# A change to a kernel

A Trainium2 kernel in raw Bass. Each change is traced through the code before it is run; then its result is given, and at the end why.

## The inputs

The reference program's inputs, by name, type and shape:

~~~text
x: float32 [16, 128, 256]
ctx_2048: float32 [16, 128, 256]
mask_BxSxS2_ff0: float32 [16, 128, 128]
g_xattn: float32 [4]
g_ffn: float32 [4]
L0_xattn_Wq: float32 [512, 256]
L0_xattn_Wk: float32 [256, 64]
L0_xattn_Wv: float32 [256, 64]
L0_xattn_Wsk: float32 [256, 64]
L0_xattn_Wsv: float32 [256, 64]
L0_xattn_Wo: float32 [256, 256]
L0_ffn_router_w: float32 [8, 256]
L0_ffn_w1: float32 [8, 256, 128]
L0_ffn_w2: float32 [8, 256, 128]
L0_ffn_w3: float32 [8, 128, 256]
L1_xattn_gamma: float32 []
L1_ffn_gate_w: float32 [8, 256]
L1_ffn_expert_w: float32 [8, 256, 256]
L1_ffn_expert_b: float32 [8, 256]
L2_xattn_wq: float32 [256, 256]
L2_xattn_bq: float32 [256]
L2_xattn_wk: float32 [256, 256]
L2_xattn_bk: float32 [256]
L2_xattn_wv: float32 [256, 256]
L2_xattn_bv: float32 [256]
L2_xattn_wo: float32 [256, 256]
L2_xattn_bo: float32 [256]
L2_ffn_factors: float32 [8, 256, 256]
L2_ffn_bias: float32 [256]
L3_ffn_w12: float32 [8, 256, 256]
L3_ffn_w3: float32 [8, 256, 128]
L3_ffn_router_w: float32 [8, 256]
L3_ffn_expert_bias: float32 [8]
L3_ffn_sw1: float32 [1024, 256]
L3_ffn_sw2: float32 [1024, 256]
L3_ffn_sw3: float32 [256, 1024]
~~~

## The kernel

This version passes the check below. Parts that the changes do not touch are left out, as marked.

~~~python
import numpy as np
from contextlib import ExitStack
import concourse.bass as bass
from concourse import mybir
F32 = mybir.dt.float32
BF16 = mybir.dt.bfloat16
F32R = mybir.dt.float32r
U32 = mybir.dt.uint32
ALU = mybir.AluOpType
ACT = mybir.ActivationFunctionType
AX = mybir.AxisListType
NB = 16
T = 128
C = 256
NC = C // 128
# ... lines 16 to 29 left out
    def __init__(self, sem, per, credit=0, base=0):
        self.sem, self.per, self.credit = sem, per, base + credit
        self.given = credit
    def at(self, item, k):
        return item * self.per + (k + self.credit)
def bass_program(nc, a, out, n_stages=8):
    ctx = ExitStack()
    with ctx:
        def sb(name, shape, dt=F32):
            return ctx.enter_context(nc.sbuf_tensor(name, shape, dt))
# ... lines 40 to 43 left out
        psum = ctx.enter_context(nc.psum_tensor("psum", [128, 8 * 512], F32))
        def bank(n, k=1):
            return psum[:, 512 * n:512 * (n + k)]
        x = sb("x", [128, NB, C])
        ident = sb("ident", [128, 128])
# ... lines 49 to 65 left out
        w_attn = sb("w_attn", [128, 2560])
# ... lines 67 to 74 left out
        PT = sb("PT", [128, 12 * 512])
# ... lines 76 to 87 left out
        rden = sb("rden", [128, 512])
        bc_sb = sb("bc_sb", [128, 512])
# ... lines 90 to 93 left out
        tail = arena[:, 10240:]
# ... lines 95 to 117 left out
        wk = sb("wk", [128, 2, 2])
# ... lines 119 to 122 left out
        sil = sb("sil", [128, 2, 2 * T])
# ... lines 124 to 128 left out
        v2 = tail[:, 0:768].rearrange("p (s l m w) -> p s l m w", s=2, l=2, m=4)
        ones2 = tail[:, 768:816]
# ... lines 131 to 134 left out
        mxr2 = sb("mxr2", [128, 2, 8])
        mxp2 = sb("mxp2", [128, 2, 3, 8], BF16)
        gg = sb("gg", [128, 1])
        cnat = sb("cnat", [128, 2, C])
# ... lines 139 to 148 stand in the diff
        wsc = sb("wsc", [128, 4, 2, 2])
        diag = staging[:, 1024:1536].rearrange("p (n m) -> p n m", n=4)
        onesf = sb("onesf", [128, 128])
        qsc = sb("qsc", [128, 2, 4])
        qt_f = sb("qt_f", [128, C])
        qx = sb("qx", [128, C], BF16)
        qxT = sb("qxT", [128, NC, T], BF16)
        q_tmp = sb("q_tmp", [128, C])
# ... lines 157 to 163 stand in the diff
        mx4 = sb("mx4", [128, 16])
        mxr4 = sb("mxr4", [128, 16])
        mxp4 = sb("mxp4", [128, 3, 16], BF16)
# ... lines 167 to 171 left out
        qoT = sb("qoT", [128, NC, T], BF16)
        def over(at, name, shape, dt=F32):
# ... lines 174 to 177 left out
        xnTh = over(q_f_at, "xnTh", [128, 2, NC, 2 * T], F32R)
        xnTl = over(arena_at + 4 * (10240 + 2880), "xnTl", [128, 2, NC, 2 * T], F32R)
# ... lines 180 to 183 left out
        hTh = over(xparts_at, "hTh", [128, 4, 2 * T], F32R)
        hTl = over(cparts_at, "hTl", [128, 4, 2 * T], F32R)
        hTf = over(rden_at, "hTf", [128, 4, 2 * T])
# ... lines 187 to 191 left out
        mskp = sb("mskp", [128, 2, 2, 2, T], F32R)
        ident_r = sb("ident_r", [128, 128], F32R)
# ... lines 194 to 222 left out
        stage_flags(0, [
            ("ctx_loaded0", 16, 0), ("ctx_loaded1", 16, 0),
            ("stats", 1, 0), ("mv", 1, 0), ("veps", 1, 0), ("rstd", 1, 0), ("xn", 1, 0), ("xnT_psum", 1, 0), ("xnT", 1, 0),
            ("qkv_psum", 1, 0), ("qkv", 2, 0), ("parts", 8, 0), ("kT_psum", 1, 0), ("qT_psum", 2, 0), ("qkT", 3, 0),
            ("sq", 6, 0), ("mx", 6, 0), ("mparts", 4, 0), ("mxT_psum", 1, 0), ("mxT", 1, 0),
            ("st", 6, 0), ("p", 6, 2), ("pv", 1, 0), ("pvc", 1, 0), ("pvT", 1, 0), ("rden", 1, 0), ("on", 1, 0), ("oT_psum", 1, 0), ("oT", 1, 0), ("y", 1, 0)])
# ... lines 229 to 244 left out
        stage_flags(2, LN + [("parts", 5, 0), ("q_stored0", 16, 0), ("q_stored1", 16, 0), ("q_loaded0", 96, 0), ("q_loaded1", 96, 0),
                             ("k_loaded0", 96, 0), ("k_loaded1", 96, 0), ("v_loaded0", 16, 0), ("v_loaded1", 16, 0), ("v", 1, 0),
                             ("sq", 4, 0), ("mx", 4, 0), ("mparts", 4, 0), ("mxT_psum", 1, 0), ("mxT", 1, 0), ("st", 4, 0), ("p", 4, 2),
# ... lines 248 to 255 stand in the diff
        ff_flags(7)
        ends[0] = (x_done.sem, NB)
        for s in (1, 3, 5, 7):
# ... lines 259 to 282 left out
        def ln_apply(s, dve, b, i4, out_):
            F = lambda n: f[s, n]
            dve.wait_ge(F("rstd").sem, F("rstd").at(b, 1))
            nc.vector.tensor_scalar(out_, x[:, b], mv[:, i4, 0:1], rstd[:, i4], ALU.subtract, ALU.mult).then_inc(F("xn").sem, 1)
        def rstd_step(st, pool):
            F = lambda n: f[st, n]
            def rs(b, s):
                pool.wait_ge(F("mv").sem, F("mv").at(b, 1))
                plain(pool)
                nc.gpsimd.tensor_scalar(veps[:, s], mv[:, s, 1:2], EPS_LN, None, ALU.add).then_inc(F("veps").sem, 1)
# ... lines 293 to 301 left out
        def split3(V, eng, src, dst, res, fl, item, k0=0):
# ... lines 303 to 324 left out
        def s0_dve(dve):
            F = lambda n: f[0, n]
            V = nc.vector
            def wait(n, b, k):
                dve.wait_ge(F(n).sem, F(n).at(b, k))
            def split(b, s):
# ... lines 331 to 335 left out
                V.tensor_copy(qp(0, 3), qv.unsqueeze(2).to_broadcast([128, H0, 3, D0])).then_inc(P.sem, 1)
# ... lines 337 to 347 left out
                V.tensor_copy(qp(1, 2), rv.unsqueeze(2).to_broadcast([128, H0, 2, D0])).then_inc(P.sem, 1)
# ... lines 349 to 361 left out
            def normalise(p):
                wait("pvT", p, 1)
                pv = bank(3).rearrange("p (m w) -> p m w", w=32)
                V.reciprocal(rden[:, 0:32].rearrange("p (m u) -> p m u", u=2), pv[:, :, 16:18]).then_inc(F("rden").sem, 1)
                wait("rden", p, 1)
                V.tensor_tensor(o_n[:].rearrange("p q h -> p (q h)").rearrange("p (m u d) -> p m u d", u=2, d=D0),
                                pv[:, :, 0:16].rearrange("p m (u d) -> p m u d", u=2),
                                rden[:, 0:32].rearrange("p (m u) -> p m u", u=2).unsqueeze(3).to_broadcast([128, 16, 2, D0]), ALU.mult).then_inc(F("on").sem, 1)
            def update(p):
                wait("y", p, 1)
                V.scalar_tensor_tensor(x[:, p], bank(2)[:, 0:C], gates[:, 0:1], x[:, p], ALU.mult, ALU.add).then_inc(x_done.sem, 1)
# ... lines 373 to 377 left out
            def body(p, b, n, s, turn, turn_b):
                if n is not None:
                    ln_stats(0, dve, n, None, 1 - s)
                for k, (qb, j, m) in enumerate(FILLS_Q):
                    w = 2 * KEYS_Q[qb][1]
                    wait("sq", b, k + 1)
                    src = bank(4 + 2 * (k % 2), 2).rearrange("p (e c) -> p e c", e=2)[:, :, 0:m * w].rearrange("p e (j w) -> p e j w", w=w)
                    V.tensor_reduce(mx0[:, qb, j:j + m].rearrange("p j e -> p e j"), src, axis=AX.X, op=ALU.max, negate=True).then_inc(F("mx").sem, 1)
                wait("mx", b, 6)
# ... lines 387 to 389 left out
                wait("mxT_psum", b, 1)
                V.tensor_copy(mxq0[0:96, :], bank(2).bitcast(BF16)[0:96, 0:128]).then_inc(F("mxT").sem, 1)
# ... lines 392 to 401 left out
        def s0_act(act):
            F = lambda n: f[0, n]
            A = nc.scalar
            def wait(n, b, k):
                act.wait_ge(F(n).sem, F(n).at(b, k))
            def copy_xnT(b, s):
                wait("xnT_psum", b, 1)
                A.copy(xnT[:, s, :, 0:T], bank(0)[:, 0:C].rearrange("p (c t) -> p c t", c=NC)).then_inc(F("xnT").sem, 1)
            def copy_qkv(b, s):
                wait("qkv_psum", b, 1)
                A.activation(q_f[:, s], bank(0)[:, 128:384], ACT.Copy, scale=float(D0) ** -0.5).then_inc(F("qkv").sem, 1)
                A.copy(kv_f[:, s], bank(0).rearrange("p (c k) -> p c k", c=4)[:, 0:4:3, :]).then_inc(F("qkv").sem, 1)
            def copy_values(p):
                wait("pv", p, 1)
                A.copy(bc_sb[:].rearrange("p (g b q) -> p b g q", b=NQB, g=G0), bank(3).rearrange("p (b g q) -> p b g q", b=NQB, g=G0)).then_inc(F("pvc").sem, 1)
            def copy_o(p):
                wait("oT_psum", p, 1)
                A.copy(oT0[:], bank(2)[:, C:2 * C].rearrange("p (c t) -> p c t", c=NC)).then_inc(F("oT").sem, 1)
# ... lines 420 to 422 left out
            def body(p, b, n, s, turn, turn_b):
                wait("kT_psum", b, 1)
                A.copy(kT0[:], bank(1).bitcast(BF16).rearrange("p (j c t) -> p j c t", j=4, c=2)).then_inc(F("qkT").sem, 1)
                for k in range(2):
                    wait("qT_psum", b, k + 1)
                    src = bank(1 + (k + 1) % 2).bitcast(BF16).rearrange("p (j g b q) -> p j b g q", j=2, g=G0, b=NQB)
                    A.copy(qT0[:, 2 * k], src[:, 0])
                    A.copy(qT0[:, 2 * k + 1], src[:, 1]).then_inc(F("qkT").sem, 1)
# ... lines 431 to 434 left out
                for k in range(6):
                    wait("st", b, k + 1)
                    A.activation(PT[:, 1024 * k:1024 * (k + 1)], bank(4 + 2 * (k % 2), 2), ACT.Exp).then_inc(F("p").sem, 1)
# ... lines 438 to 442 left out
        def s0_pe(pe):
            F = lambda n: f[0, n]
            MM = nc.tensor.matmul
            def wait(n, b, k):
                pe.wait_ge(F(n).sem, F(n).at(b, k))
# ... lines 448 to 460 left out
            def values(b, s, blocks, halves=(0, 1)):
                ptv = PT[:].rearrange("p (k e j r) -> p k e j r", k=6, e=2, j=4)
# ... lines 463 to 471 left out
                if blocks[-1] == NQB - 1 and halves[-1] == 1:
                    t.then_inc(F("pv").sem, 1)
            def transpose_values(p):
                wait("pvc", p, 1)
                for g in range(G0):
                    t = nc.tensor.transpose(bank(3)[:, 128 * g:128 * (g + 1)], bc_sb[:, 128 * g:128 * (g + 1)], ident[:])
                t.then_inc(F("pvT").sem, 1)
            def transpose_o(p):
                wait("on", p, 1)
# ... lines 481 to 498 left out
            def body(p, b, n, s, turn, turn_b):
# ... lines 500 to 509 left out
                for k in range(2):
# ... lines 511 to 521 left out
                    t.then_inc(F("qT_psum").sem, 1)
# ... lines 523 to 525 left out
                for k, (qb, j0, m) in enumerate(FILLS_Q):
# ... lines 527 to 529 left out
                    else:
                        wait("mx", b, k - 1)
# ... lines 532 to 543 left out
                    t.then_inc(F("sq").sem, 1)
# ... lines 545 to 548 left out
                nc.tensor.transpose(bank(2).bitcast(BF16)[0:96, 0:128], mxp0[:].rearrange("p a r -> p (a r)"), identb[:]).then_inc(F("mxT_psum").sem, 1)
                if n is not None:
                    transpose_xn(n, 1 - s)
                wait("mxT", b, 1)
                for k, (qb, c) in enumerate(FILLS_T):
                    if k < 2:
                        wait("mx", b, 5 + k)
# ... lines 556 to 570 left out
                    t.then_inc(F("st").sem, 1)
# ... lines 572 to 594 left out
        def quant(dve, src, dst, sc, tmp, fl, item, k0, amax_done=False):
# ... lines 596 to 598 left out
            V.tensor_reduce(sc[:, 0:1], src, axis=AX.X, op=ALU.max, apply_absolute_value=True).then_inc(fl.sem, 1)
            settle(1)
            V.tensor_scalar(sc[:, 1:2], sc[:, 0:1], 1.0 / 127.0, 1e-8, ALU.mult, ALU.max).then_inc(fl.sem, 1)
            settle(2)
            V.reciprocal(sc[:, 2:3], sc[:, 1:2]).then_inc(fl.sem, 1)
            settle(3)
            V.tensor_scalar(tmp, src, sc[:, 2:3], 127.0, ALU.mult, ALU.min).then_inc(fl.sem, 1)
            settle(4)
            V.tensor_scalar(tmp, tmp, -127.0, MAGIC, ALU.max, ALU.add).then_inc(fl.sem, 1)
# ... lines 608 to 612 left out
        def s4_weight_quant(dve, n):
# ... lines 614 to 620 left out
            nc.vector.tensor_scalar(diag[:, n], ident[:], wsc[:, n].rearrange("p a b -> p (a b)")[:, 1:2], None, ALU.mult).then_inc(wprep.sem, 1)
# ... lines 622 to 665 left out
        def ff_front_act(st, act, p, s):
            F = lambda n: f[st, n]
            act.wait_ge(F("xnT_psum").sem, F("xnT_psum").at(p, 1))
            nc.scalar.copy(xnT[:, s], bank(0).rearrange("p (c t) -> p c t", c=NC)).then_inc(F("xnT").sem, 1)
            if st != 5:
                nc.scalar.copy(xnTh[:, s], bank(0).rearrange("p (c t) -> p c t", c=NC)).then_inc(F("xnTh").sem, 1)
# ... lines 672 to 756 left out
        def glu_pe(st, pe):
            F = lambda n: f[st, n]
            MM = nc.tensor.matmul
# ... lines 760 to 810 left out
        def glu_act(st, act):
            F = lambda n: f[st, n]
            units, when = {1: 8, 7: 16}[st], WHEN[st]
            def high(b, i):
                act.wait_ge(F("h").sem, F("h").at(b, i + 1))
                nc.scalar.copy(hTh[:, i % 4], hTf[:, i % 4]).then_inc(F("hh").sem, 1)
# ... lines 817 to 844 left out
        def glu_dve(st, dve):
# ... lines 846 to 848 left out
            def multiply(b, j):
                dve.wait_ge(F("silu").sem, F("silu").at(b, j + 1))
                dve.wait_ge(F("y").sem, F("y").at(b, j - 3))
                V.tensor_tensor(hTf[:, j % 4], sil[:, j % 2], bank(2 + j % 2)[:, 256:512], ALU.mult).then_inc(F("h").sem, 1)
# ... lines 853 to 860 left out
            def add(b, s, i):
# ... lines 862 to 903 left out
            def add_shared(p):
                dve.wait_ge(F("y").sem, F("y").at(p, units))
                dve.wait_ge(F("acc").sem, F("acc").at(p, 8))
                V.scalar_tensor_tensor(x[:, bass.ds(2 * p, 2)], bank(6).rearrange("p (u c) -> p u c", u=2), gates[:, 7:8], x[:, bass.ds(2 * p, 2)],
                                       ALU.mult, ALU.add).then_inc(F("acc").sem, 1)
# ... lines 909 to 919 left out
        def s3_pe(pe):
            F = lambda n: f[3, n]
            MM = nc.tensor.matmul
# ... lines 923 to 947 left out
        def s3_act(act):
# ... lines 949 to 951 left out
            def first():
                for j in range(4):
                    if j == 1:
                        front(0, 0)
                    nc.scalar.copy(w3h[:, :, 512 * j:512 * (j + 1)], w3e[:, :, 512 * j:512 * (j + 1)]).then_inc(w3_high, 1)
            pipeline(act, first, lambda p, b, n, s, turn, turn_b: front(n, 1 - s) if n is not None else None, lambda p, s: None, n_items=NB // 2)
        def s3_dve(dve):
# ... lines 959 to 971 left out
            def body(p, b, n, s, turn, turn_b):
# ... lines 973 to 976 left out
                for j in range(4):
                    dve.wait_ge(F("y").sem, F("y").at(b, j + 1))
                    for e in range(2):
                        for u in range(2):
# ... lines 981 to 983 left out
                            nc.vector.scalar_tensor_tensor(x[:, 2 * b + u], bank(2 + 2 * (j % 2) + u)[:, C * e:C * (e + 1)], cw[:, s, u, 2 * j + e:2 * j + e + 1],
                                                           x[:, 2 * b + u], ALU.mult, ALU.add).then_inc(acc.sem, 1)
# ... lines 986 to 1010 left out
        def s5_dve(dve):
# ... lines 1012 to 1016 left out
            def body(p, b, n, s, turn, turn_b):
                xs = x[:, bass.ds(2 * b, 2)]
                V.tensor_tensor(xs, xs, fb[:].unsqueeze(1).to_broadcast([128, 2, C]), ALU.add).then_inc(F("bias").sem, 1)
# ... lines 1020 to 1024 left out
                V.scalar_tensor_tensor(xs, bank(2 + s).rearrange("p (u c) -> p u c", u=2), gs5[:], xs, ALU.mult, ALU.add).then_inc(F("acc").sem, 1)
# ... lines 1026 to 1054 left out
                    sp.wait_ge(F("st").sem, F("st").at(b, 4))
# ... lines 1056 to 1059 left out
        def s2_pool(pool):
# ... lines 1061 to 1063 left out
            def lay(b, s, turn, wait=True):
                pool.wait_ge(F(f"v_loaded{s}").sem, F(f"v_loaded{s}").at(turn, 16))
                plain(pool)
                if wait:
                    pool.wait_ge(F("pv").sem, F("pv").at(b, -1))
# ... lines 1069 to 1072 left out
            P.memset(tail[:, 0:816], 0.0).then_inc(v2_ready, 1)
# ... lines 1074 to 1090 left out
        def s2_dve(dve):
            F = lambda n: f[2, n]
            V = nc.vector
            def wait(n, b, k):
                dve.wait_ge(F(n).sem, F(n).at(b, k))
# ... lines 1096 to 1101 left out
            def finish(p):
                wait("pv", p, 1)
                V.reciprocal(bc_sb[:, 0:C], bank(3)[:, C:2 * C]).then_inc(F("rden").sem, 1)
                wait("rden", p, 1)
                V.scalar_tensor_tensor(q_tmp[:], bank(3)[:, 0:C], gg[:], bc_sb[:, 0:C], ALU.mult, ALU.mult).then_inc(F("on").sem, 1)
                wait("on", p, 1)
                V.tensor_tensor(x[:, p], x[:, p], q_tmp[:], ALU.add).then_inc(x_done.sem, 1)
# ... lines 1109 to 1115 left out
            def body(p, b, n, s, turn, turn_b):
                if n is not None:
                    ln_stats(2, dve, n, None, s)
                for k in range(4):
                    wait("sq", b, k + 1)
                    V.tensor_reduce(mx2[:, k // 2, 4 * (k % 2):4 * (k % 2) + 4], bank(4 + 2 * (k % 2), 2).rearrange("p (h l) -> p h l", h=4),
                                    axis=AX.X, op=ALU.max, negate=True).then_inc(F("mx").sem, 1)
                wait("mx", b, 4)
                split3(V, dve, mx2[:], lambda n: mxp2[:, :, n], mxr2[:], F("mparts"), b)
                wait("mxT_psum", b, 1)
                V.tensor_copy(mxq2[0:24, :], bank(1).bitcast(BF16)[0:24, 0:256]).then_inc(F("mxT").sem, 1)
# ... lines 1127 to 1131 left out
        def s2_act(act):
            F = lambda n: f[2, n]
            def body(p, b, n, s, turn, turn_b):
                for k in range(4):
                    act.wait_ge(F("st").sem, F("st").at(b, k + 1))
                    nc.scalar.activation(PT[:, 1024 * k:1024 * (k + 1)], bank(4 + 2 * (k % 2), 2), ACT.Exp, scale=0.25).then_inc(F("p").sem, 1)
            pipeline(act, lambda: None, body, lambda p, s: None, ahead=2)
        def s2_pe(pe):
            F = lambda n: f[2, n]
            MM = nc.tensor.matmul
            def wait(n, b, k):
                pe.wait_ge(F(n).sem, F(n).at(b, k))
            def values(b, s, parts):
                ptv = PT[:, 0:4096].rearrange("p (m e l q) -> p m e l q", m=4, e=2, l=2)
# ... lines 1146 to 1157 left out
                if parts[-1] == 3:
                    t.then_inc(F("pv").sem, 1)
            def body(p, b, n, s, turn, turn_b):
                wait(f"q_loaded{s}", turn_b, 96)
                wait(f"k_loaded{s}", turn_b, 96)
                for k in range(4):
                    if k < 2:
                        wait("p", b, k - 1)
                    else:
                        wait("mx", b, k - 1)
                    qt, h0 = k // 2, 4 * (k % 2)
                    for h in range(4):
                        t = MM(bank(4 + 2 * (k % 2), 2)[:, 256 * h:256 * (h + 1)], qop[:, s, h0 + h, 128 * qt:128 * (qt + 1)], kop[:, s, h0 + h], start=True, stop=True)
                    t.then_inc(F("sq").sem, 1)
# ... lines 1172 to 1175 left out
                wait("mparts", b, 4)
# ... lines 1177 to 1179 left out
                t.then_inc(F("mxT_psum").sem, 1)
                if p is not None:
                    values(p, 1 - s, range(3, 4))
                wait("mxT", b, 1)
                for k in range(4):
                    if k < 2:
                        wait("mx", b, 3 + k)
                    else:
                        wait("p", b, k - 1)
                    for j in range(2):
                        h = 2 * k + j
                        for lt in range(2):
                            o = bank(4 + 2 * (k % 2) + j)[:, 256 * lt:256 * (lt + 1)]
                            MM(o, sel2[:, h], mxq2[:], start=True, stop=False)
                            t = MM(o, kop[:, s, h, 128 * lt:128 * (lt + 1)], qop[:, s, h], start=False, stop=True)
                    t.then_inc(F("st").sem, 1)
            pipeline(pe, lambda: pe.wait_ge(v2_ready, 2), body, lambda p, s: values(p, s, range(4)), ahead=2)
        def s4_sp(sp):
            F = lambda n: f[4, n]
            def load(b, s):
                sp.dma_start(ctxT[:, s], a["ctxT"][:, b]).then_inc(F(f"ctx_loaded{s}").sem, 16)
                sp.dma_start(msk[:, s, 0], a["mask"][:, b]).then_inc(F(f"msk_loaded{s}").sem, 16)
                sp.dma_start(msk[:, s, 1], a["maskT"][:, b]).then_inc(F(f"msk_loaded{s}").sem, 16)
# ... lines 1203 to 1210 left out
        def s4_pool(pool):
            F = lambda n: f[4, n]
            P = nc.gpsimd
            rs = rstd_step(4, pool)
            def split(b, s, turn, wait=True):
# ... lines 1216 to 1222 stand in the diff
                P.tensor_tensor(mskp[:, s, :, 1], msk[:, s], mskp[:, s, :, 0].bitcast(F32), ALU.subtract).then_inc(F("msk").sem, 1)
            rs(0, 0)
            split(0, 0, 0, False)
# ... lines 1226 to 1231 left out
        def s4_dve(dve):
            F = lambda n: f[4, n]
            V = nc.vector
            def wait(n, b, k):
                dve.wait_ge(F(n).sem, F(n).at(b, k))
            def quantise(b, s):
                ln_apply(4, dve, b, s, xn[:, s, 0])
                wait("xn", b, 1)
                quant(dve, xn[:, s, 0], qx[:], qsc[:, s], qt_f[:], F("quant"), b, 0)
            def scale(b, s):
# ... lines 1242 to 1263 stand in the diff
                if n is not None:
                    wait("qdve", n, 3)
                wait("y", p, 1)
                fin = F("fin")
                V.scalar_tensor_tensor(q_tmp[:], bank(3)[:, 0:C], osc[:, 1:2], rows4[:, 4], ALU.mult, ALU.mult).then_inc(fin.sem, 1)
                wait("fin", p, 1)
                V.tensor_tensor(q_tmp[:], q_tmp[:], rows4[:, 2], ALU.add).then_inc(fin.sem, 1)
                wait("fin", p, 2)
                V.tensor_tensor(x[:, p], x[:, p], q_tmp[:], ALU.add).then_inc(x_done.sem, 1)
            def first():
                ln_stats(4, dve, 0, None, 0)
                quantise(0, 0)
                scale(0, 0)
# ... lines 1277 to 1284 stand in the diff
                if n is not None:
                    quantise(n, 1 - s)
                wait("mxT_psum", b, 1)
                V.tensor_copy(mxq4[0:48, :], bank(2).bitcast(BF16)[0:48, 0:128]).then_inc(F("mxT").sem, 1)
# ... lines 1289 to 1298 left out
        def s4_act(act):
            F = lambda n: f[4, n]
            A = nc.scalar
            def wait(n, b, k):
                act.wait_ge(F(n).sem, F(n).at(b, k))
            def copy_x(b):
                wait("xT_psum", b, 1)
# ... lines 1306 to 1312 stand in the diff
                A.copy(qT4[:, s], bank(0).rearrange("p (g t) -> p g t", g=4)).then_inc(F("qT").sem, 1)
            def copy_o(p):
                wait("oT_psum", p, 1)
                A.copy(qoT[:], bank(3).bitcast(BF16)[:, 512:768].rearrange("p (c t) -> p c t", c=2)).then_inc(F("oT").sem, 1)
            def first():
                copy_x(0)
                copy_k(0, 0)
# ... lines 1320 to 1331 stand in the diff
                if n is not None:
                    copy_k(n, 1 - s)
                if p is not None:
                    copy_o(p)
# ... lines 1336 to 1338 left out
        def s4_pe(pe):
            F = lambda n: f[4, n]
            MM = nc.tensor.matmul
            def wait(n, b, k):
                pe.wait_ge(F(n).sem, F(n).at(b, k))
            def transpose_x(b):
                wait("quant", b, 6)
                for c in range(2):
                    t = nc.tensor.transpose(bank(0).bitcast(BF16)[:, 128 * c:128 * (c + 1)], qx[:, 128 * c:128 * (c + 1)], identb[:])
                t.then_inc(F("xT_psum").sem, 1)
            def project(b, s, turn):
                wait(f"ctx_loaded{s}", turn, 16)
                for c in range(2):
                    MM(bank(1)[:, C:2 * C], ctxT[:, s, c], wvT[:, c], start=(c == 0), stop=(c == 1))
                wait("xT", b, 1)
# ... lines 1354 to 1360 stand in the diff
            def transpose_q(b):
                wait("qdve", b, 3)
                qv = qpad[:].rearrange("p h d -> p (h d)")
# ... lines 1364 to 1372 stand in the diff
                plain(pe)
# ... lines 1374 to 1386 stand in the diff
                for c in range(2):
                    t = nc.tensor.transpose(bank(3).bitcast(BF16)[:, 512 + 128 * c:512 + 128 * (c + 1)], qo[:, 128 * c:128 * (c + 1)], identb[:])
                t.then_inc(F("oT_psum").sem, 1)
            def output(p):
                wait("oT", p, 1)
                for c in range(2):
                    t = MM(bank(3)[:, 0:C], qoT[:, c], qwT[:, 1, c], start=(c == 0), stop=(c == 1))
# ... lines 1394 to 1396 left out
                project(0, 0, 0)
                transpose_q(0)
            def body(p, b, n, s, turn, turn_b):
# ... lines 1400 to 1436 stand in the diff
                    transpose_o(p)
                if n is not None:
                    transpose_q(n)
# ... lines 1440 to 1469 left out
        def s6_dve(dve):
# ... lines 1471 to 1477 left out
            def body(p, b, n, s, turn, turn_b):
# ... lines 1479 to 1484 left out
                nc.vector.scalar_tensor_tensor(x[:, b], bank(4 + s)[:, 0:C], gates[:, 3:4], x[:, b], ALU.mult, ALU.add).then_inc(x_done.sem, 1)
            pipeline(dve, first, body, lambda p, s: None, ahead=2)
        def s6_act(act):
            F = lambda n: f[6, n]
            with act.Fori(0, NB // 2) as i:
                for s in range(2):
                    b = i * 2 + s
                    act.wait_ge(F("s_psum").sem, F("s_psum").at(b, 1))
                    nc.scalar.activation(sgm[:, s], bank(2 + s).rearrange("p (n m) -> p n m", n=2), ACT.Sigmoid, scale=float(T) ** -0.5).then_inc(F("s").sem, 1)
                    act.wait_ge(F(f"w7_raw{s}").sem, F(f"w7_raw{s}").at(i, 16))
                    nc.scalar.copy(w7h[:, bass.ds(b * W7C, W7C)], w7_raw[:, s]).then_inc(F("w7_high").sem, 1)
        def s6_pe(pe):
            F = lambda n: f[6, n]
            MM = nc.tensor.matmul
# ... lines 1499 to 1538 left out
        def _(sp):
# ... lines 1540 to 1550 left out
            sp.dma_start(rows4[:, 0:3], a["rows4"]).then_inc(loaded_later, 16)
# ... lines 1552 to 1556 left out
            if n_stages > 2:
                s2_sp(sp)
                sp.dma_start(wkT, a["wkT"]).then_inc(w_loaded[3], 16)
                sp.dma_start(wvT, a["wvT"]).then_inc(w_loaded[3], 16)
                sp.dma_start(sel4, a["sel4"].bitcast(BF16)).then_inc(w_loaded[3], 16)
# ... lines 1562 to 1579 left out
        def _(act):
# ... lines 1581 to 1585 left out
            A = nc.scalar
            A.activation(gates[:, 0:8], gates[:, 0:8], ACT.Tanh).then_inc(gates_ready, 1)
            for s in range(2):
                A.copy(q_parts[:, s, :, 48:64], q_const[:].rearrange("p (h r) -> p h r", h=H0))
                A.copy(k_parts[:, s, :, :, 48:64], k_const[:].rearrange("p (c h r) -> p c h r", c=2, h=HK0)).then_inc(gates_ready, 1)
# ... lines 1591 to 1600 left out
        def _(dve):
# ... lines 1602 to 1623 left out
            V.tensor_tensor(gg[:], gates[:, 1:2], gates[:, 8:9], ALU.mult).then_inc(G.sem, 1)
# ... lines 1625 to 1639 left out
            if n_stages > 4:
                stage_over(dve, 4)
                V.tensor_copy(ident_r[:], ident[:]).then_inc(G.sem, 1)
                dve.wait_ge(G.sem, 2)
                dve.wait_ge(v4_ready, 2)
                s4_dve(dve)
            if n_stages > 5:
                stage_over(dve, 5)
                V.tensor_scalar(fb[:], fb[:], gates[:, 6:7], None, ALU.mult).then_inc(G.sem, 1)
# ... lines 1649 to 1657 left out
        def _(pool):
# ... lines 1659 to 1677 left out
            for s in range(1 if n_stages > 2 else 0, n_stages):
# ... lines 1679 to 1681 left out
                elif s == 4:
# ... lines 1683 to 1686 left out
                    for k in range(1, 8):
                        pool.wait_ge(fsum_ready, k)
                        P.tensor_tensor(fsum, fsum, fv[:, k], ALU.add).then_inc(fsum_ready, 1)
                else:
                    pool_stage(s, pool)
# ... lines 1692 to 1700 stand in the diff
            pe.wait_ge(prep_w.sem, 1)
            give(pe, [(1, "y")])
            s0_pe(pe)
# ... lines 1704 to 1721 left out
def layouts(inp):
    def bf16(v):
        u = np.ascontiguousarray(v, np.float32).view(np.uint32).astype(np.uint64)
# ... lines 1725 to 1727 left out
    def chunks(w):
        return np.ascontiguousarray(w.reshape(NC, 128, -1).transpose(1, 0, 2))
# ... lines 1730 to 1755 left out
    slopes = np.power(np.float32(2.0), -8.0 * np.arange(H0, dtype=np.float32) / H0).astype(np.float32)
    qc = np.zeros((128, H0, R0), np.float32)
    rest = slopes.copy()
    for part in range(3):
        p = back(bf16(rest))
        qc[:, :, 48 + part] = p.reshape(HK0, G0).T.reshape(-1)
        rest = rest - p
    kc = np.zeros((128, 2, HK0, R0), np.float32)
    kc[:, :, :, 48:51] = (np.arange(T) - 64)[:, None, None, None]
    d["q_const"], d["k_const"] = bf16(qc[:, :, 48:].reshape(128, -1)), bf16(kc[..., 48:].reshape(128, -1))
    def units(gate, value, down):
        up = np.stack([gate, value], 2).reshape(-1, NC, 128, 2, 128).transpose(2, 0, 1, 3, 4)
        return up.reshape(128, -1), down.transpose(1, 0, 2).reshape(128, -1)
    up, down = units(inp["L0_ffn_w1"], inp["L0_ffn_w2"], inp["L0_ffn_w3"])
    d["w13"] = np.ascontiguousarray(np.concatenate([up, down, chunks(inp["L1_ffn_expert_w"].transpose(2, 0, 1).reshape(C, -1)).reshape(128, -1)], 1))
    w12 = inp["L3_ffn_w12"].transpose(0, 2, 1)
    s1, s2 = (inp[n].reshape(8, 128, C).transpose(0, 2, 1) for n in ("L3_ffn_sw1", "L3_ffn_sw2"))
    down = np.concatenate([inp["L3_ffn_w3"].transpose(0, 2, 1), inp["L3_ffn_sw3"].T.reshape(8, 128, C)])
    d["w7"] = np.ascontiguousarray(np.concatenate(units(np.concatenate([w12[:, :, :128], s1]), np.concatenate([w12[:, :, 128:], s2]), down), 1))
    d["wr"] = np.ascontiguousarray(np.stack([chunks(inp[n].T) for n in ("L0_ffn_router_w", "L1_ffn_gate_w", "L3_ffn_router_w")], 1))
    d["iota8"] = np.ascontiguousarray(np.broadcast_to(np.arange(8, dtype=np.float32), (128, 8)))
    d["sbias"] = np.ascontiguousarray(np.broadcast_to(inp["L3_ffn_expert_bias"], (128, 8)))
    d["eb"] = np.ascontiguousarray(inp["L1_ffn_expert_b"].reshape(128, 16))
    d["ctx"] = np.ascontiguousarray(inp["ctx_2048"].transpose(1, 0, 2))
    d["ctxT16"] = np.ascontiguousarray(inp["ctx_2048"].reshape(NB, 8, 16, 2, 128).transpose(4, 0, 3, 1, 2).reshape(128, NB, 256))
    sel = np.zeros((96, 8, 128), np.float32)
# ... lines 1782 to 1793 stand in the diff
    d["mask"] = np.ascontiguousarray(inp["mask_BxSxS2_ff0"].transpose(1, 0, 2))
    d["maskT"] = np.ascontiguousarray(inp["mask_BxSxS2_ff0"].transpose(2, 0, 1))
    sel = np.zeros((96, 16, 128), np.float32)
    for h in range(16):
        sel[h:48:16, h] = 1.0
    d["sel4"] = bf16(sel)
    d["w5"] = np.ascontiguousarray(inp["L2_ffn_factors"].reshape(8, NC, 128, C).transpose(2, 0, 1, 3).reshape(128, -1))
    d["fb"] = np.ascontiguousarray(np.broadcast_to(inp["L2_ffn_bias"], (128, C)))
    return d
def kernel(**inputs):
# ... lines 1804 to 1812 left out
    out = nc.dram_tensor("out", (T, NB, C), F32, kind="ExternalOutput").ap()
    bass_program(nc, a, out)
    r = _run(nc, [arrays], core_ids=[0])
    return _np.ascontiguousarray(r.results[0]["out"].transpose(1, 0, 2))
~~~

## The check

Each version is built for the chip and then run in the instruction-level simulator with its race detector on. The run must end, and the outputs must be finite and agree with the reference within bounds. A version can fail by a data race, a semaphore race, a deadlock, NaN or inf, wrong values, a read of memory that it has not written, or a refusal by the build. The simulator fills memory that was never written with NaN and refuses most reads of bytes that still belong to an earlier tile.

## Change 1, to the kernel above

~~~diff
--- before.py
+++ after.py
@@ -139,10 +139,10 @@
         cparts_at = here()
         cparts = sb("cparts", [128, 2, 3, C], BF16)
         cres = sb("cres", [128, C])
-        wkT = w_attn[:, 0:1024].rearrange("p (c g m) -> p c g m", c=NC, g=4)
+        wkT = w_attn[:, 0:512].rearrange("p (c g m) -> p c g m", c=NC, g=2)
         wvT = w_attn[:, 1024:1536].rearrange("p (c n) -> p c n", c=NC)
         sel4 = w_attn[0:96, 1536:2560].bitcast(BF16).rearrange("p (h m) -> p h m", h=16)
-        bkc = sb("bkc", [128, 4])
+        bkc = sb("bkc", [128, 2])
         rows4 = sb("rows4", [128, 5, C])
         qwT = sb("qwT", [128, 2, NC, C], BF16)
         qw = sb("qw", [128, 2, 2, C], BF16)
@@ -157,7 +157,7 @@
         qpad = sb("qpad", [128, 16, 32])
         qT4 = qT0[:].rearrange("p j b g q -> p (j b g q)").bitcast(F32).rearrange("p (s g t) -> p s g t", s=2, g=4)
         kT4 = k_parts[:].rearrange("p s c h r -> p (s c h r)").bitcast(F32).rearrange("p (s g t) -> p s g t", s=2, g=4)
-        v4 = tail[:, 0:2688].rearrange("p (s r w) -> p s r w", s=2, r=4)
+        v4 = tail[:, 0:1024].rearrange("p (s h w) -> p s h w", s=2, h=16)
         v4_ready = sem("v4_ready")
         msk = q_f[:].rearrange("p s (w t) -> p s w t", w=2)
         mxq4 = sb("mxq4", [96, 128], BF16)
@@ -248,8 +248,8 @@
                              ("pv", 1, 0), ("rden", 1, 0), ("on", 1, 0)])
         ff_flags(3)
         stage_flags(4, LN + [("ctx_loaded0", 16, 0), ("ctx_loaded1", 16, 0), ("msk_loaded0", 32, 0), ("msk_loaded1", 32, 0), ("msk", 2, 0), ("quant", 6, 0), ("xT_psum", 1, 0), ("xT", 1, 0), ("q_psum", 1, 0), ("k_psum", 1, 0),
-                             ("qdve", 3, 0), ("k", 4, 0), ("qT_psum", 1, 0), ("qT", 1, 0), ("sq", 2, 0), ("mx", 2, 0), ("mparts", 4, 0),
-                             ("mxT_psum", 1, 0), ("mxT", 1, 0), ("st", 2, 0), ("p", 2, 2), ("pv", 1, 0), ("pvc", 1, 0), ("pvT", 1, 0), ("rden", 1, 0), ("on", 1, 0),
+                             ("qdve", 3, 0), ("k", 2, 0), ("qT_psum", 1, 0), ("qT", 1, 0), ("sq", 1, 0), ("mx", 2, 0), ("mparts", 4, 0),
+                             ("mxT_psum", 1, 0), ("mxT", 1, 0), ("st", 1, 0), ("p", 2, 2), ("pv", 1, 0), ("pvc", 1, 0), ("pvT", 1, 0), ("rden", 1, 0), ("on", 1, 0),
                              ("oquant", 6, 0), ("oT_psum", 1, 0), ("oT", 1, 0), ("y", 1, 0), ("fin", 2, 0)])
         ff_flags(5)
         stage_flags(6, LN + [("w7_raw0", 16, 0), ("w7_raw1", 16, 0), ("w7_high", 1, 0), ("w7_low", 1, 0), ("ctx_loaded0", 16, 0), ("ctx_loaded1", 16, 0), ("rows_loaded0", 16, 0), ("rows_loaded1", 16, 0), ("s_psum", 1, 0), ("s", 1, 0), ("y", 1, 0)])
@@ -1216,7 +1216,7 @@
                 pool.wait_ge(F(f"msk_loaded{s}").sem, F(f"msk_loaded{s}").at(turn, 32))
                 plain(pool)
                 if wait:
-                    pool.wait_ge(F("st").sem, F("st").at(b, -2))
+                    pool.wait_ge(F("st").sem, F("st").at(b, -1))
                     plain(pool)
                 P.tensor_copy(mskp[:, s, :, 0], msk[:, s]).then_inc(F("msk").sem, 1)
                 pool.wait_ge(F("msk").sem, F("msk").at(b, 1))
@@ -1242,22 +1242,21 @@
                 wait("q_psum", b, 1)
                 D = F("qdve")
                 V.scalar_tensor_tensor(q_tmp[:], bank(1)[:, 0:C], qsc[:, s, 1:2], rows4[:, 3], ALU.mult, ALU.mult).then_inc(D.sem, 1)
-                for r in range(4):
-                    t = V.tensor_tensor(v4[:, s, r].rearrange("p (g w) -> p g w", w=84)[:, :, 0:16], bank(1)[:, C:2 * C].rearrange("p (g r d) -> p r g d", r=4, d=16)[:, r],
-                                        rows4[:, 1].rearrange("p (g r d) -> p r g d", r=4, d=16)[:, r], ALU.add)
+                V.tensor_tensor(v4[:, s, :, 0:16], bank(1)[:, C:2 * C].rearrange("p (h d) -> p h d", d=16), rows4[:, 1].rearrange("p (h d) -> p h d", d=16), ALU.add).then_inc(D.sem, 1)
+                dve.wait_ge(D.sem, D.at(b, 1))
+                for e in range(2):
+                    t = V.tensor_tensor(qpad[:].rearrange("p (g e r) w -> p g e r w", e=2, r=4)[:, :, e, :, 16 * e:16 * e + 16],
+                                        q_tmp[:].rearrange("p (g e r d) -> p g e r d", g=2, e=2, r=4)[:, :, e],
+                                        rows4[:, 0].rearrange("p (g e r d) -> p g e r d", g=2, e=2, r=4)[:, :, e], ALU.add)
                 t.then_inc(D.sem, 1)
-                dve.wait_ge(D.sem, D.at(b, 1))
-                V.tensor_tensor(qpad[:, :, 0:16], q_tmp[:].rearrange("p (h d) -> p h d", d=16), rows4[:, 0].rearrange("p (h d) -> p h d", d=16), ALU.add).then_inc(D.sem, 1)
             def finish(p):
                 wait("pvT", p, 1)
-                pv = bank(3)[:, 0:272].rearrange("p (r m) -> p r m", m=68)
-                V.reciprocal(rden[:, 0:16].rearrange("p (r g) -> p r g", g=4), pv[:, :, 64:68]).then_inc(F("rden").sem, 1)
+                pv = bank(3).rearrange("p (h w) -> p h w", w=32)
+                V.reciprocal(rden[:, 0:16].unsqueeze(2), pv[:, :, 16:17]).then_inc(F("rden").sem, 1)
                 wait("rden", p, 1)
                 ov = o_n[:].rearrange("p q h -> p (q h)")
-                for r in range(4):
-                    t = V.tensor_tensor(ov.rearrange("p (g r d) -> p r g d", r=4, d=16)[:, r], pv[:, r, 0:64].rearrange("p (g d) -> p g d", d=16),
-                                        rden[:, 4 * r:4 * r + 4].unsqueeze(2).to_broadcast([128, 4, 16]), ALU.mult)
-                t.then_inc(F("on").sem, 1)
+                V.tensor_tensor(ov.rearrange("p (g r d) -> p r g d", r=4, d=16), pv.rearrange("p (r g) w -> p r g w", r=4)[:, :, :, 0:16],
+                                rden[:, 0:16].rearrange("p (r g) -> p r g", r=4).unsqueeze(3).to_broadcast([128, 4, 4, 16]), ALU.mult).then_inc(F("on").sem, 1)
                 wait("on", p, 1)
                 quant(dve, ov, qo[:], osc[:], qt_f[:], F("oquant"), p, 0)
             def update(p, n):
@@ -1277,8 +1276,8 @@
             def body(p, b, n, s, turn, turn_b):
                 if n is not None:
                     ln_stats(4, dve, n, None, 1 - s)
+                wait("sq", b, 1)
                 for k in range(2):
-                    wait("sq", b, k + 1)
                     V.tensor_reduce(mx4[:, 8 * k:8 * k + 8], bank(4 + 2 * k, 2).rearrange("p (h l) -> p h l", h=8), axis=AX.X, op=ALU.max, negate=True).then_inc(F("mx").sem, 1)
                 wait("mx", b, 2)
                 split3(V, dve, mx4[:], lambda r: mxp4[:, r], mxr4[:], F("mparts"), b)
@@ -1306,7 +1305,7 @@
                 A.copy(qxT[:], bank(0).bitcast(BF16)[:, 0:256].rearrange("p (c t) -> p c t", c=2)).then_inc(F("xT").sem, 1)
             def copy_k(b, s):
                 wait("k_psum", b, 1)
-                for g in range(4):
+                for g in range(2):
                     A.activation(kT4[:, s, g], bank(2)[:, 128 * g:128 * (g + 1)], ACT.Identity, bias=bkc[:, g:g + 1]).then_inc(F("k").sem, 1)
             def copy_q(b, s):
                 wait("qT_psum", b, 1)
@@ -1320,12 +1319,12 @@
                 copy_q(0, 0)
             def copy_values(p):
                 wait("pv", p, 1)
-                A.copy(bc_sb[0:68], bank(3)[0:68]).then_inc(F("pvc").sem, 1)
+                A.copy(bc_sb[:], bank(3)).then_inc(F("pvc").sem, 1)
             def body(p, b, n, s, turn, turn_b):
                 if p is not None:
                     copy_values(p)
+                wait("st", b, 1)
                 for k in range(2):
-                    wait("st", b, k + 1)
                     A.activation(PT[:, 1024 * k:1024 * (k + 1)], bank(4 + 2 * k, 2), ACT.Exp).then_inc(F("p").sem, 1)
                     if k == 0 and n is not None:
                         copy_x(n)
@@ -1354,7 +1353,7 @@
                 for c in range(2):
                     t = MM(bank(1)[:, 0:C], qxT[:, c], qwT[:, 0, c], start=(c == 0), stop=(c == 1))
                 t.then_inc(F("q_psum").sem, 1)
-                for g in range(4):
+                for g in range(2):
                     for c in range(2):
                         t = MM(bank(2)[:, 128 * g:128 * (g + 1)], wkT[:, c, g], ctxT[:, s, c], start=(c == 0), stop=(c == 1))
                 t.then_inc(F("k_psum").sem, 1)
@@ -1364,9 +1363,10 @@
                 for g in range(4):
                     t = nc.tensor.transpose(bank(0)[:, 128 * g:128 * (g + 1)], qv[:, 128 * g:128 * (g + 1)], ident[:])
                 t.then_inc(F("qT_psum").sem, 1)
-            def add_mask(s, which, r):
-                for part in range(2):
-                    MM(bank(4 + r), ident_r[:], mskp[:, s, which, part].unsqueeze(1).to_broadcast([128, 4, T]), start=(part == 0), stop=False, skip_group_check=True)
+            def add_mask(s, which, k):
+                for r in (2 * k, 2 * k + 1):
+                    for part in range(2):
+                        MM(bank(4 + r), ident_r[:], mskp[:, s, which, part].unsqueeze(1).to_broadcast([128, 4, T]), start=(part == 0), stop=False, skip_group_check=True)
             def values(p, s):
                 ptv = PT[:, 0:2048].rearrange("p (r g q) -> p r g q", r=4, g=4)
                 pe.wait_ge(x_done.sem, p + 2 * NB)
@@ -1374,13 +1374,14 @@
                 for r in range(4):
                     wait("p", p, r // 2 + 1)
                     for g in range(4):
-                        t = MM(bank(3)[0:68, 128 * r:128 * (r + 1)], v4[:, s, r, 68 * g:68 * (g + 1)], ptv[:, r, g], start=(r == 0 and g == 0), stop=(g == 3), skip_group_check=True)
+                        t = MM(bank(3)[32 * g:32 * (g + 1), 128 * r:128 * (r + 1)], v4[:, s, 4 * g + r], ptv[:, r, g],
+                               start=(r == 0), stop=(r == 3), skip_group_check=True)
                 t.then_inc(F("pv").sem, 1)
             def transpose_values(p):
                 wait("pvc", p, 1)
                 plain(pe)
                 for r in range(4):
-                    t = nc.tensor.transpose(bank(3)[:, 68 * r:68 * (r + 1)], bc_sb[0:68, 128 * r:128 * (r + 1)], ident[0:68, 0:68])
+                    t = nc.tensor.transpose(bank(3)[:, 128 * r:128 * (r + 1)], bc_sb[:, 128 * r:128 * (r + 1)], ident[:])
                 t.then_inc(F("pvT").sem, 1)
             def transpose_o(p):
                 wait("oquant", p, 6)
@@ -1400,37 +1401,33 @@
                 wait("msk", b, 2)
                 for k in range(2):
                     wait("p", b, k - 1)
-                    for r in (2 * k, 2 * k + 1):
-                        add_mask(s, 0, r)
-                    if k == 0:
-                        wait("k", b, 4)
-                        wait("qT", b, 1)
-                    for g in range(4):
-                        for r in (2 * k, 2 * k + 1):
-                            t = MM(bank(4 + r)[:, 128 * g:128 * (g + 1)], qT4[32 * r:32 * r + 16, s, g], kT4[32 * r:32 * r + 16, s, g], start=False, stop=True, skip_group_check=True)
-                    t.then_inc(F("sq").sem, 1)
+                    add_mask(s, 0, k)
+                wait("k", b, 2)
+                wait("qT", b, 1)
+                for g in range(4):
+                    for r in range(4):
+                        t = MM(bank(4 + r)[:, 128 * g:128 * (g + 1)], qT4[32 * r:32 * r + 32, s, g], kT4[32 * r:32 * r + 32, s, g // 2], start=False, stop=True, skip_group_check=True)
+                t.then_inc(F("sq").sem, 1)
                 if p is not None:
                     values(p, 1 - s)
+                for k in range(2):
+                    wait("mx", b, k + 1)
+                    add_mask(s, 1, k)
                 wait("mparts", b, 4)
                 plain(pe)
                 nc.tensor.transpose(bank(2).bitcast(BF16)[0:48, 0:128], mxp4[:].rearrange("p r h -> p (r h)"), identb[:]).then_inc(F("mxT_psum").sem, 1)
-                for k in range(2):
-                    wait("mx", b, k + 1)
-                    for r in (2 * k, 2 * k + 1):
-                        add_mask(s, 1, r)
-                    for r in (2 * k, 2 * k + 1):
-                        if r == 0:
-                            wait("mxT", b, 1)
-                        for g in range(4):
-                            MM(bank(4 + r)[:, 128 * g:128 * (g + 1)], sel4[:, 4 * r + g], mxq4[:], start=False, stop=False, skip_group_check=True)
+                if p is not None:
+                    transpose_values(p)
+                wait("mxT", b, 1)
+                for r in range(4):
                     for g in range(4):
-                        for r in (2 * k, 2 * k + 1):
-                            t = MM(bank(4 + r)[:, 128 * g:128 * (g + 1)], kT4[32 * r:32 * r + 16, s, g], qT4[32 * r:32 * r + 16, s, g], start=False, stop=True, skip_group_check=True)
-                    t.then_inc(F("st").sem, 1)
-                    if k == 0 and n is not None:
-                        transpose_x(n)
-                    if k == 0 and p is not None:
-                        transpose_values(p)
+                        MM(bank(4 + r)[:, 128 * g:128 * (g + 1)], sel4[:, 4 * r + g], mxq4[:], start=False, stop=False, skip_group_check=True)
+                for g in range(4):
+                    for r in range(4):
+                        t = MM(bank(4 + r)[:, 128 * g:128 * (g + 1)], kT4[32 * r:32 * r + 32, s, g // 2], qT4[32 * r:32 * r + 32, s, g], start=False, stop=True, skip_group_check=True)
+                t.then_inc(F("st").sem, 1)
+                if n is not None:
+                    transpose_x(n)
                 if n is not None:
                     project(n, 1 - s, turn)
                 if p is not None:
@@ -1692,9 +1689,7 @@
                 if s == 3:
                     nc.gpsimd.memset(v4, 0.0).then_inc(v4_ready, 1)
                     pool.wait_ge(v4_ready, 1)
-                    for g in range(4):
-                        t = nc.gpsimd.memset(v4[:, :, :, 69 * g + 64:69 * g + 65], 1.0)
-                    t.then_inc(v4_ready, 1)
+                    nc.gpsimd.memset(v4[:, :, :, 16:17], 1.0).then_inc(v4_ready, 1)
         @block.tensor
         def _(pe):
             pe.wait_ge(loaded_c, LOADS_0)
@@ -1782,12 +1777,9 @@
     for h in range(8):
         sel[h:24:8, h] = 1.0
     d["sel2"] = bf16(sel)
-    wk = np.zeros((C, 4, 4, 32), np.float32)
-    wk[..., :16] = inp["L2_xattn_wk"].T.reshape(C, 4, 4, 16)
-    d["wkT"] = np.ascontiguousarray(chunks(wk.reshape(C, -1)).reshape(128, NC, 4, 128))
-    bk = np.zeros((4, 4, 32), np.float32)
-    bk[..., :16] = inp["L2_xattn_bk"].reshape(4, 4, 16)
-    d["bkc"] = np.ascontiguousarray(bk.reshape(4, 128).T)
+    wk = inp["L2_xattn_wk"].T.reshape(C, 2, 2, 4, 16).transpose(0, 1, 3, 2, 4)
+    d["wkT"] = np.ascontiguousarray(chunks(wk.reshape(C, -1)).reshape(128, NC, 2, 128))
+    d["bkc"] = np.ascontiguousarray(inp["L2_xattn_bk"].reshape(2, 2, 4, 16).transpose(0, 2, 1, 3).reshape(2, 128).T)
     d["wvT"] = chunks(inp["L2_xattn_wv"].T)
     d["rows4"] = np.ascontiguousarray(np.broadcast_to(np.stack([inp["L2_xattn_bq"], inp["L2_xattn_bv"], inp["L2_xattn_bo"]]), (128, 3, C)))
     d["w4n"] = np.ascontiguousarray(np.stack([inp[n].reshape(2, 128, C).transpose(1, 0, 2) for n in ("L2_xattn_wq", "L2_xattn_wo")], 1).reshape(128, -1))
~~~

### Trace

1. Hunks in order.
- `wkT` shrinks to `w_attn[:, 0:512]`, g=2; `bkc` becomes [128, 2].
- `v4` becomes `tail[:, 0:1024]` as [s=2, h=16, w=32].
- Stage 4 flags: `k` 4→2, `sq` 2→1, `st` 2→1 per item.
- Pool `split`: wait on `st` goes from `at(b, -2)` to `at(b, -1)`.
- DVE `scale`: one write of `v4`, two writes of `qpad` (e = 0, 1) into half `16*e`; `qdve` three increments.
- DVE `finish`: reads all of bank 3 as [16, 32]; one multiply into `ov`.
- DVE body: a single `sq` wait.
- ACT `copy_k`: two groups. `copy_values`: 128 partitions. A single `st` wait.
- PE `project`: two K groups in bank 2. `add_mask` loops over banks 4+2k, 5+2k.
- PE `values`: output on partitions 32g of bank 3. `transpose_values`: 128-wide blocks.
- PE body: 32-row contractions, `add_mask(s, 1, k)` and `transpose_values` moved earlier, `transpose_x` later.
- Pool memset of ones into `v4[..., 16:17]`.
- Host: `wkT`, `bkc` packed without padding.

2. Counts. `k`: two activations, `wait("k", b, 2)` needs 2b+2. `sq`, `st`: one increment per item, waited at b+1. `qdve`: scalar_tensor_tensor, the `v4` write, the last `qpad` write: 3, and `at(b, 1)` covers the `q_tmp` writer. Pool's `st` wait: before, 2b−2 meant item b−2 done; now b−1 means items 0..b−2 done. For b=2 it is 1, for b=15 it is 14. Item b−2 is the last reader of `mskp[:, s]`. The SP loader of stage 4 (lines 1203–1210) is left out. The printed counts all agree.

3. Head packing. Is the 32-row contraction the right head? `wk` goes (G, e, r, d) → (G, r, e, d), so `kT4[:, s, G]` has partition 32r+16e+d for head 8G+4e+r; `bkc` uses the same permutation. `qpad` slot h=(G, e, r) gets its q in columns 16e..16e+15. Transpose block g holds slots 4g..4g+3, so G=g//2, e=g%2, rows 32r+16e. For g=3, r=1: head 13, `kT4[32:64, s, 1]` holds heads 9 (rows 32–47) and 13 (rows 48–63); q of 13 stands on rows 48–63. This matches provided the other half of each `qpad` slot is zero.

4. Is the other half zero? Before, columns 16:32 of `qpad` went through the fp32 PE transpose (`qv[:, 128*g:128*(g+1)]`) into bank 0, which ACT's `copy_q` reads whole, and were never written by `scale`, so in the passing version some omitted line initialises at least those columns. Now slots with e=0 need columns 16:32 to be zero, and slots with e=1 need columns 0:16, which `scale` no longer writes. The initialising line is left out; the printed lines do not settle whether it covers the whole of `qpad` with zero. This remains an open risk.

5. `values` and the written-bits. The Trainium skill, "PSUM — Partial Sum Buffer", states that a starting matmul clears the bits of its bank only on the quadrants it writes. At r=0, g=0..3 each clears quadrant g and writes columns 0:128. At r=1..3 the columns 128r:128r+128 have clear bits and are overwritten, once each. `v4[:, s, 4g+r]` is [128, 32], giving M=32 at partition 32g, a legal column position. Bank 3 is fully written before `A.copy(bc_sb[:], bank(3))`, and `v4` is zeroed whole, with ones in column 16.

6. `finish` layout. After the transposes, column 128r+32g+w belongs to head 4g+r. `pv` index h = 4r+g, so `rden[4r+g]` is that head's denominator, and `rden` viewed `(r g)` pairs correctly with `pv.rearrange("p (r g) w -> p r g w")`. Both inputs have axes [p, r, g, d].

7. The output of that multiply. It is `ov.rearrange("p (g r d) -> p r g d", r=4, d=16)`. The right-hand side reorders to r, g, so element [r, g, d] lands at column 64g+16r+d, head 4g+r. For r=1, g=2: head 9, column 144; source column 128+64=192, produced from `v4[:, s, 9]`. Correct. Three free dims on each operand, one PSUM input.

8. Banks 4–7, second pass. `add_mask(s, 1, 0)` waits `mx` 2b+1, after the reduce of banks 4–5 completes; banks 6–7 wait 2b+2. While PE writes banks 4–5, DVE reads 6–7: disjoint. First pass: `wait("p", b, k-1)` with credit 2 is unchanged and precedes each `add_mask`. ACT's Exp on both halves follows `st` at b+1, raised by the last matmul; matmuls finish in program order by the Trainium skill, "TensorE: Matmul & The Clock Gate".

9. Row tiles. Bank 4+r takes only row tile 32r in the score matmuls. The order g outer, r inner follows full-height matmuls into the same bank, the sequence the code had for two banks; the tile now has 32 rows, base 32r for both operands including r=3 at 96. Legal positions are 0/32/64/96.

10. Bank 2. The `mxp4` transpose writes it after `mparts`, which follows `mx`, `sq` and `wait("k", b, 2)`, so ACT's `copy_k(b)` is finished. `project(n)` rewrites bank 2 after `wait("mxT", b, 1)`, DVE's copy complete. Ordered.

11. Bank 0. `transpose_x(n)` overwrites it after `wait("qT", b, 1)`. ACT's `copy_x(n)` sits after Exp k=0 and waits `xT_psum`; PE issues `transpose_x(n)` right after `st`, needing `quant` of n, which DVE does before `wait("mxT_psum")`. No cycle. `project(n)` waits `xT`, which ACT gives after Exp 0.

12. Bank 3. `values(p)` waits `x_done` at p+2·NB. `transpose_values(p)` waits `pvc`; ACT's `copy_values(p)` opens its body and needs only `pv`, raised earlier by PE. DVE's `finish` waits `pvT`. The transposes now cover columns 256:384, where `transpose_o` writes bf16 512:768; that waits `oquant` 6, after `on`, so `pv` has been read. `bc_sb` rewrite by `copy_values(p+1)` follows `pv` of p+1, a later PE instruction than the transposes.

13. `kT4`, `qT4`, `v4`, `qpad` reuse. `copy_k(n, 1-s)` writes the slot last read by item p, after ACT's `st` wait for b. `scale(n)` writes `v4[:, 1-s]` after `q_psum` of n, later on PE than `values(p)`; `qpad` likewise after `transpose_q(b)`. The two `qpad` writes are disjoint, and the increment rides on the second; the VectorE queue is strict FIFO. `PT` is rewritten only after `st` of b, behind `values(p)`.

14. Weighing. No printed line gives a race, a cycle, a refused operand or a layout mismatch. The unsettled point is the initialisation of `qpad` in step 4, on an unseen line. The riskiest new printed access is the early `add_mask(s, 1, k)` over banks DVE is reducing, closed by `wait("mx", b, k + 1)`. The version is expected to pass.

Verdict before the run: it passes the check (chance of passing: 66 in 100).

### Result

The version passed the check.

## Why change 1 passed

A near version failed with a data race:

~~~text
PsumBankConflict: PSUM bank conflict (core 0): DVE READ(psum) and the earlier PE WRITE(psum) both use PSUM bank 4, partitions 0-31, and nothing orders them: the earlier instruction is PE instruction #7548 and engine DVE is only synchronized with PE instructions through #7546.
Prior Instruction I-8883 :  PE Matmult out=[dt.float32@psum_set+2304:[[4096, 128], [1, 256]]] in=[dt.float32r@mskp_set+128:[[1024, 128], [0, 2], [1, 128]], dt.float32r@ident_r_set:[[128, 128], [1, 128]]] start_tensor_calc=False stop_tensor_calc=False tile_size=(128, 128) tile_position=(0, 0) 
[cut]
~~~

From that version to this one (the hunks that bear on the fault; 3 others are left out):

~~~diff
--- before.py
+++ after.py
@@ -249,6 +249,6 @@
         ff_flags(3)
         stage_flags(4, LN + [("ctx_loaded0", 16, 0), ("ctx_loaded1", 16, 0), ("msk_loaded0", 32, 0), ("msk_loaded1", 32, 0), ("msk", 2, 0), ("quant", 6, 0), ("xT_psum", 1, 0), ("xT", 1, 0), ("q_psum", 1, 0), ("k_psum", 1, 0),
-                             ("qdve", 3, 0), ("k", 2, 0), ("qT_psum", 1, 0), ("qT", 1, 0), ("sq", 2, 0), ("mx", 2, 0), ("mparts", 4, 0),
-                             ("mxT_psum", 1, 0), ("mxT", 1, 0), ("st", 2, 0), ("p", 2, 2), ("pv", 1, 0), ("pvc", 1, 0), ("pvT", 1, 0), ("rden", 1, 0), ("on", 1, 0),
+                             ("qdve", 3, 0), ("k", 2, 0), ("qT_psum", 1, 0), ("qT", 1, 0), ("sq", 1, 0), ("mx", 2, 0), ("mparts", 4, 0),
+                             ("mxT_psum", 1, 0), ("mxT", 1, 0), ("st", 1, 0), ("p", 2, 2), ("pv", 1, 0), ("pvc", 1, 0), ("pvT", 1, 0), ("rden", 1, 0), ("on", 1, 0),
                              ("oquant", 6, 0), ("oT_psum", 1, 0), ("oT", 1, 0), ("y", 1, 0), ("fin", 2, 0)])
         ff_flags(5)
@@ -1195,6 +1195,4 @@
                     t.then_inc(F("st").sem, 1)
             pipeline(pe, lambda: pe.wait_ge(v2_ready, 2), body, lambda p, s: values(p, s, range(4)), ahead=2)
-        def half_banks(k):
-            return bank(4, 4).rearrange("p (r x) -> p r x", r=4)[:, :, 256 * k:256 * (k + 1)]
         def s4_sp(sp):
             F = lambda n: f[4, n]
@@ -1278,8 +1277,7 @@
                 if n is not None:
                     ln_stats(4, dve, n, None, 1 - s)
+                wait("sq", b, 1)
                 for k in range(2):
-                    wait("sq", b, k + 1)
-                    V.tensor_reduce(mx4[:, 8 * k:8 * k + 8].rearrange("p (r e) -> p r e", e=2), half_banks(k).rearrange("p r (e l) -> p r e l", e=2),
-                                    axis=AX.X, op=ALU.max, negate=True).then_inc(F("mx").sem, 1)
+                    V.tensor_reduce(mx4[:, 8 * k:8 * k + 8], bank(4 + 2 * k, 2).rearrange("p (h l) -> p h l", h=8), axis=AX.X, op=ALU.max, negate=True).then_inc(F("mx").sem, 1)
                 wait("mx", b, 2)
                 split3(V, dve, mx4[:], lambda r: mxp4[:, r], mxr4[:], F("mparts"), b)
@@ -1367,23 +1365,22 @@
                 t.then_inc(F("qT_psum").sem, 1)
             def add_mask(s, which, k):
-                for r in range(4):
+                for r in (2 * k, 2 * k + 1):
                     for part in range(2):
-                        MM(bank(4 + r)[:, 256 * k:256 * (k + 1)], ident_r[:], mskp[:, s, which, part].unsqueeze(1).to_broadcast([128, 2, T]),
-                           start=(part == 0), stop=False, skip_group_check=True)
+                        MM(bank(4 + r), ident_r[:], mskp[:, s, which, part].unsqueeze(1).to_broadcast([128, 4, T]), start=(part == 0), stop=False, skip_group_check=True)
             def values(p, s):
-                ptv = PT[:, 0:2048].rearrange("p (k r e q) -> p k r e q", k=2, r=4, e=2)
+                ptv = PT[:, 0:2048].rearrange("p (r g q) -> p r g q", r=4, g=4)
                 pe.wait_ge(x_done.sem, p + 2 * NB)
                 plain(pe)
-                for g in range(4):
-                    wait("p", p, g // 2 + 1)
-                    for r in range(4):
-                        t = MM(bank(3)[32 * r:32 * (r + 1), 128 * g:128 * (g + 1)], v4[:, s, 4 * g + r], ptv[:, g // 2, r, g % 2],
-                               start=(g == 0), stop=(g == 3), skip_group_check=True)
+                for r in range(4):
+                    wait("p", p, r // 2 + 1)
+                    for g in range(4):
+                        t = MM(bank(3)[32 * g:32 * (g + 1), 128 * r:128 * (r + 1)], v4[:, s, 4 * g + r], ptv[:, r, g],
+                               start=(r == 0), stop=(r == 3), skip_group_check=True)
                 t.then_inc(F("pv").sem, 1)
             def transpose_values(p):
                 wait("pvc", p, 1)
                 plain(pe)
-                for g in range(4):
-                    t = nc.tensor.transpose(bank(3)[:, 128 * g:128 * (g + 1)], bc_sb[:, 128 * g:128 * (g + 1)], ident[:])
+                for r in range(4):
+                    t = nc.tensor.transpose(bank(3)[:, 128 * r:128 * (r + 1)], bc_sb[:, 128 * r:128 * (r + 1)], ident[:])
                 t.then_inc(F("pvT").sem, 1)
             def transpose_o(p):
@@ -1406,32 +1403,30 @@
                     wait("p", b, k - 1)
                     add_mask(s, 0, k)
-                    if k == 0:
-                        wait("k", b, 2)
-                        wait("qT", b, 1)
-                    for g in (2 * k, 2 * k + 1):
-                        for r in range(4):
-                            t = MM(bank(4 + r)[:, 128 * g:128 * (g + 1)], qT4[32 * r:32 * r + 32, s, g], kT4[32 * r:32 * r + 32, s, k], start=False, stop=True, skip_group_check=True)
-                    t.then_inc(F("sq").sem, 1)
+                wait("k", b, 2)
+                wait("qT", b, 1)
+                for g in range(4):
+                    for r in range(4):
+                        t = MM(bank(4 + r)[:, 128 * g:128 * (g + 1)], qT4[32 * r:32 * r + 32, s, g], kT4[32 * r:32 * r + 32, s, g // 2], start=False, stop=True, skip_group_check=True)
+                t.then_inc(F("sq").sem, 1)
                 if p is not None:
                     values(p, 1 - s)
+                for k in range(2):
+                    wait("mx", b, k + 1)
+                    add_mask(s, 1, k)
                 wait("mparts", b, 4)
                 plain(pe)
                 nc.tensor.transpose(bank(2).bitcast(BF16)[0:48, 0:128], mxp4[:].rearrange("p r h -> p (r h)"), identb[:]).then_inc(F("mxT_psum").sem, 1)
-                for k in range(2):
-                    wait("mx", b, k + 1)
-                    add_mask(s, 1, k)
-                    if k == 0:
-                        wait("mxT", b, 1)
-                    for g in (2 * k, 2 * k + 1):
-                        for r in range(4):
-                            MM(bank(4 + r)[:, 128 * g:128 * (g + 1)], sel4[:, 8 * k + 2 * r + g % 2], mxq4[:], start=False, stop=False, skip_group_check=True)
-                    for g in (2 * k, 2 * k + 1):
-                        for r in range(4):
-                            t = MM(bank(4 + r)[:, 128 * g:128 * (g + 1)], kT4[32 * r:32 * r + 32, s, k], qT4[32 * r:32 * r + 32, s, g], start=False, stop=True, skip_group_check=True)
-                    t.then_inc(F("st").sem, 1)
-                    if k == 0 and n is not None:
-                        transpose_x(n)
-                    if k == 0 and p is not None:
-                        transpose_values(p)
+                if p is not None:
+                    transpose_values(p)
+                wait("mxT", b, 1)
+                for r in range(4):
+                    for g in range(4):
+                        MM(bank(4 + r)[:, 128 * g:128 * (g + 1)], sel4[:, 4 * r + g], mxq4[:], start=False, stop=False, skip_group_check=True)
+                for g in range(4):
+                    for r in range(4):
+                        t = MM(bank(4 + r)[:, 128 * g:128 * (g + 1)], kT4[32 * r:32 * r + 32, s, g // 2], qT4[32 * r:32 * r + 32, s, g], start=False, stop=True, skip_group_check=True)
+                t.then_inc(F("st").sem, 1)
+                if n is not None:
+                    transpose_x(n)
                 if n is not None:
                     project(n, 1 - s, turn)
~~~

The weak place is PSUM banks 4–7, where TensorE writes masks and scores and VectorE reduces them.

The near version split each bank by columns, `half_banks(k)`, with two `sq` increments per item. After the first increment VectorE could read columns 0:256 of all four banks, while TensorE went on to `add_mask(s, 0, 1)` in columns 256:512 of the same banks. The message fits: `psum_set+2304` is 4·512+256, 256 wide, and `mskp_set+128` with `start_tensor_calc=False` is s=0, which=0, part=1. The DVE instruction is cut from the message; the only printed VectorE read of bank 4 in stage 4 is the `tensor_reduce` of `half_banks(k)`, and at k=0 it waits only for the first `sq` increment, which comes before that mask matmul.

The rule comes from the message and from the Trainium skill, "PSUM — Partial Sum Buffer": two engines must be kept apart per bank and quadrant, even on disjoint columns.

Here `t.then_inc(F("sq").sem, 1)` rides on the last of the 16 score matmuls, after both first-pass `add_mask` calls, and VectorE's single `wait("sq", b, 1)` precedes both reduces. Matmuls finish in program order, as step 8 cites. The halves are whole banks, `bank(4 + 2 * k, 2)` and `for r in (2 * k, 2 * k + 1)`, so after `wait("mx", b, k + 1)` at k=0 TensorE writes banks 4–5 while VectorE reads at most banks 6–7, and at k=1 both reduces are done.

The trace in hindsight. Steps 2 and 8 decided it: one `sq` increment per item, and halves made of whole banks. Step 14 ranked the second-pass `add_mask` riskiest; the near version broke on the first-pass one, which `wait("sq", b, 1)` closes.

Step 4 rested on the left-out initialisation of `qpad`; the matching values settle that the unwritten halves held zero. Steps 2, 10 and 12 leaned on left-out lines: the loader, `split3`, the call of `finish`. Step 9 rested on the earlier code's sequence, and step 13 took VectorE's FIFO queue as completion order; both on the chip are not run.

To carry over. When a change repartitions PSUM work between a matmul producer and a VectorE or ScalarE reader, list the banks each semaphore count releases and the banks TensorE writes next. A split by columns within one bank and quadrant does not separate the two engines; a split by whole banks, or an increment on the last matmul, does.
